# A change to a kernel

A Trainium2 kernel in raw Bass. Each change is traced through the code before it is run; then its result is given, and at the end why.

## The inputs

From the reference program:

~~~python
kernel_name = 'mk_adj_preln_d4_adj_r2_de0d44'
~~~

The reference program's inputs, by name, type and shape:

~~~text
x: float32 [2048, 256]
adj: float32 [2048, 2048]
L0_gnn_weight: float32 [256, 256]
L0_gnn_bias: float32 [256]
L2_gnn_W: float32 [256, 1024]
L2_gnn_a: float32 [4, 512, 1]
L3_gnn_weight: float32 [256, 256]
~~~

## The kernel

This version passes the check below. Parts that the changes do not touch are left out, as marked.

~~~python
from contextlib import ExitStack
import concourse.bass as bass
from concourse import mybir
F32 = mybir.dt.float32
F16 = mybir.dt.float16
ALU = mybir.AluOpType
ACT = mybir.ActivationFunctionType
AX_X = mybir.AxisListType.X
RMAX = bass.bass_isa.ReduceOp.max
P = 128
KB = 1024
ADJ_SCALE = 256.0
H_SCALE = 16.0
W_SCALE = 16.0
# ... lines 15 to 17 left out
SLOPE = 0.01
def gnn_stack(nc, x_d, adj_d, w0_d, b0_d, w2_d, a2_d, w3_d, out_d):
    N, D = x_d.shape
    NB = N // P
    DC = D // P
    HEADS = a2_d.shape[0]
    HD = HEADS * D
    DE = D + 1
    DS = D + 2
    QB = 4
    NQ = NB // QB
    HALF = N // 2
    HBK = NB // 2
    TG = 4
    SLOTS = 6
    HALVES = 2 * NB
    XP = NB // 4
# ... lines 35 to 40 stand in the diff
        def sb(name, shape, dt):
            return ctx.enter_context(nc.sbuf_tensor(name, shape, dt))
        def sem(name):
            return ctx.enter_context(nc.semaphore(name))
        x = sb("x", [P, NB, D], F32)
        ident = sb("ident", [P, P], F32)
# ... lines 47 to 62 left out
        amax = sb("amax", [P, 4], F32)
        row_n = sb("row_n", [P, 2, 4], F32)
        cnt = sb("cnt", [P, NB], F32)
        c_row = sb("c_row", [P, NB], F32)
# ... lines 67 to 77 left out
        def view(off, shape, dt):
            size = 4 if dt == F32 else 2
            n = 1
            for s in shape:
                n *= s
            words = (n * size + 3) // 4
            v = arena[:, off // 4:off // 4 + words]
            if dt == F16:
                v = v.bitcast(F16)
            if len(shape) == 1:
                return v
            names = " ".join("abcd"[:len(shape)])
            return v.rearrange(f"p ({names}) -> p {names}", **{"abcd"[k]: s for k, s in enumerate(shape)})
        nat = view(0, [NB, 2, NB, P], F16)
# ... lines 92 to 103 left out
        h1_hi = view(H1, [NB, DS], F16)
        h1_lo = view(H1 + NB * DS * 2, [NB, D], F16)
        STG = 162 * KB
        slots = [view(STG + 4 * KB * k, [HALF], F32) for k in range(5)] + [view(G0 + 12 * KB, [HALF], F32)]
        LN = 178 * KB
        ln_relu = view(LN, [2, D], F32)
        nat_max = view(LN + 2 * KB, [N], F16)
        HT = HEADS * NB * DS * 2
# ... lines 112 to 127 stand in the diff
        ht_hi = view(0, [HEADS, NB, DS], F16)
        ht_lo = view(HT, [HEADS, NB, DS], F16)
        PR = 2 * HT
# ... lines 131 to 133 left out
        U = PR + 16 * KB
        u_bc = view(U, [HEADS, N], F32)
        RING3 = U + 32 * KB
# ... lines 137 to 140 left out
        bat_tail = view(PR + 2 * KB, [2, 2 * DC, P], F16)
        head_out = view(RING3 + 28 * KB, [QB, D], F32)
        xw = view(RING3 + 32 * KB, [NB, D], F16)
        up_t = view(RING3 + 32 * KB, [P], F32)
# ... lines 145 to 157 stand in the diff
            if i < 2:
                return adjt_early[i].rearrange("p (g m) -> p g m", g=QB)
            g = TG * ((i - 2) % 4)
            return e_in[:, :, g:g + TG, :].rearrange("p r j n -> p r (j n)")
# ... lines 162 to 165 left out
        ps = ctx.enter_context(nc.psum_tensor("ps", [P, 8, 512], F32))
# ... lines 167 to 170 left out
        w3_in = sem("w3_in")
        w2_in = sem("w2_in")
# ... lines 173 to 179 stand in the diff
        deg_done = sem("deg_done")
        max_made = sem("max_made")
# ... lines 182 to 203 left out
        y_ps = sem("y_ps")
        y_taken = sem("y_taken")
# ... lines 206 to 210 left out
        h1_lo_done = sem("h1_lo_done")
        ones_col = sem("ones_col")
# ... lines 213 to 228 stand in the diff
        c_done = sem("c_done")
        ve2 = sem("ve2")
# ... lines 231 to 237 left out
        wa_part = sem("wa_part")
        w2_hi_done = sem("w2_hi_done")
        w2_lo_done = sem("w2_lo_done")
# ... lines 241 to 268 left out
        adjt_in = [sem(f"adjt_in{k}") for k in range(6)]
# ... lines 270 to 280 left out
        def _(sp):
# ... lines 282 to 284 left out
            def load_x(p):
                sp.dma_start(x[:, XP * p:XP * p + XP, :], x_rows[:, XP * p:XP * p + XP, :]).then_inc(x_in[p], 16)
            for p in range(4):
                load_x(p)
            sp.dma_start(w0_f, w0_d.rearrange("(c p) d -> p c d", p=P)).then_inc(w0_in, 16)
            for n in range(SLOTS):
                load_half(n)
            for n in range(SLOTS, HALVES):
                sp.wait_ge(nat_lo_done, n - SLOTS + 1)
                load_half(n)
# ... lines 295 to 344 stand in the diff
                        sp.dma_start(e_in[:, r, TG * g:TG * g + TG, :].rearrange("p j n -> p (j n)"),
                                     adjt_dram[QB * q + r][:, TG * g * P:(TG * g + TG) * P]
                                     ).then_inc(e_loaded[g], 16)
            sp.wait_ge(l1_ps, NB)
            load_e(0)
            sp.wait_ge(ut_done, 1)
            sp.dma_start(u_dram.rearrange("t h n -> (t h) n"), up_t[0:HEADS * NB, :]).then_inc(u_out, 16)
            sp.wait_ge(u_out, 16)
            for h in range(HEADS):
# ... lines 354 to 369 stand in the diff
            def store_out(t):
                sp.wait_ge(o_done, t + 1)
                sp.dma_start(out_rows[t], x[:, t, :]).then_inc(out_sent, 16)
            for i in range(6, NB):
                sp.wait_ge(at3_lo_done, i - 3)
# ... lines 375 to 379 left out
            sp.wait_ge(out_sent, 16 * NB)
        @block.gpsimd
        def _(pool):
# ... lines 383 to 401 left out
            for p in range(4):
                nc.gpsimd.dma_start(x[:, XP * p:XP * p + XP, :],
                                    b0_d.partition_broadcast(P).unsqueeze(1).broadcast_to([P, XP, D]),
                                    accum_op=ALU.add).then_inc(bias_in[p], 16)
# ... lines 406 to 413 left out
            def inverse_count(t):
                pool.wait_ge(counted, t + 1)
                nc.gpsimd.tensor_scalar(cnt[:, t:t + 1], cnt[:, t:t + 1], NORM_EPS ** 2, None, ALU.max
                                        ).then_inc(floored, 1)
# ... lines 418 to 441 stand in the diff
            pe.wait_ge(consts, 4)
            def turn_w3():
                pe.wait_ge(w3_signed, 1)
                for c in range(DC):
# ... lines 446 to 500 left out
            def layer0(t):
                if t >= 4:
                    pe.wait_ge(y_taken, t - 3)
                bank = ACC0[t % 4]
                for j in range(NB):
                    mm(ps[:, bank, 0:D], nat[:, t, 0, j, :], g_hi[:, j, :], start=(j == 0), stop=False)
                    mm(ps[:, bank, 0:D], nat[:, t, 0, j, :], g_lo[:, j, :], start=False, stop=False)
                    ins = mm(ps[:, bank, 0:D], nat[:, t, 1, j, :], g_hi[:, j, :], start=False,
                             stop=(j == NB - 1))
                ins.then_inc(y_ps, 1)
            for j in range(NB):
                pe.wait_ge(g_lo_done, j + 1)
                s, e = (j == 0), (j == NB - 1)
                for b in range(2):
                    mm(ps[:, ACC0[b], 0:D], nat[:, b, 0, j, :], g_hi[:, j, :], start=s, stop=False)
                    mm(ps[:, ACC0[b], 0:D], nat[:, b, 0, j, :], g_lo[:, j, :], start=False, stop=False)
# ... lines 517 to 544 stand in the diff
                    j = TG * g + a
# ... lines 546 to 554 stand in the diff
                b = t % 2
                pe.wait_ge(h2_hi_done, t + 1)
# ... lines 557 to 564 left out
            def scores(t):
                pe.wait_ge(h2_t_done, t + 1)
                n = 0
                for ha, wb in ((0, wa_hi), (0, wa_lo), (1, wa_hi)):
                    for c in range(DC):
                        ins = mm(ps[:, 7, t * 2 * HEADS:(t + 1) * 2 * HEADS],
                                 h2_t[:, ha * DC + c, t * P:(t + 1) * P], wb[:, c, :], start=(n == 0),
                                 stop=(n == 5), skip_group_check=True)
# ... lines 573 to 585 stand in the diff
                    if g == 3 and t >= 2:
                        if t == 2:
# ... lines 588 to 601 left out
            pe.wait_ge(w2_lo_done, 4)
            pe.wait_ge(l1_taken, NB - 1)
            h2_transposes(NB - 2)
            ht_block(0)
            scores(NB - 2)
            pe.wait_ge(l1_taken, NB)
# ... lines 608 to 614 stand in the diff
            ht_block(2, (1,))
            pe.wait_ge(dmax_spread, 1)
            nc.tensor.transpose(ps[:, 7, 384:384 + HEADS], dmax_rows[0:HEADS, :], ident[0:HEADS, 0:HEADS]
# ... lines 618 to 623 left out
            nc.tensor.transpose(ps[0:HEADS * NB, 7, 0:P], up_i[:, :, :].rearrange("p t h -> p (t h)"),
                                ident[:, :]).then_inc(ut_ps, 1)
            for t in range(4, NB):
                ht_block(t)
            def head_products(q, head, first):
                b = head % 2
                group = q * HEADS + head
                for j in range(NB):
# ... lines 632 to 645 left out
                    slot = j % 4
                    for r in range(QB):
                        if j == 0 and not (first and head < 2):
                            pe.wait_ge(head_scaled, (group - 2) * QB + r + 1)
                        bank = HEAD_BANK[b] + r
                        hi = p_hi[:, slot, r * P:(r + 1) * P]
# ... lines 652 to 710 left out
        def _(act):
# ... lines 712 to 718 left out
            def h0_relu(t):
# ... lines 720 to 724 left out
                nc.scalar.activation(hrelu[:, t % 2, :], x[:, t, :], ACT.Relu, bias=neg_shift[:, t:t + 1],
                                     scale=rstd[:, t:t + 1]).then_inc(relu0, 1)
# ... lines 727 to 732 left out
            def hw_copy(t):
                act.wait_ge(hw_ps, t + 1)
                nc.scalar.activation(hw[:, t, :], ps[:, 2 + t % 2, 0:D], copy,
                                     scale=1.0 / (H_SCALE * W_SCALE)).then_inc(hw_done, 1)
# ... lines 737 to 754 left out
            for t in range(NB):
# ... lines 756 to 758 left out
                nc.scalar.activation(g_hi[:, t, :], hw[:, t, :], copy,
                                     scale=dinv_in[:, t:t + 1]).then_inc(g_hi_done, 1)
            def h1_high(t):
                act.wait_ge(relu1, t + 1)
# ... lines 763 to 782 stand in the diff
                act.wait_ge(relu2, t + 1)
                act.wait_ge(rs2, t + 1)
                nc.scalar.activation(h2_hi[:, b, :], h2_relu[:, b, :], copy, scale=row_n[:, b, 2:3]
                                     ).then_inc(h2_hi_done, 1)
            def h2_turned(t):
                act.wait_ge(h2_t_ps, t + 1)
# ... lines 789 to 844 stand in the diff
                                 scale=SLOPE).then_inc(exps, 1)
            act.wait_ge(exps, 1)
            nc.scalar.activation(w_j[:, :, :].rearrange(flat), w_j[:, :, :].rearrange(flat), ACT.Exp,
                                 scale=1.0 - SLOPE).then_inc(exps, 1)
            act.wait_ge(up_arg, 1)
# ... lines 850 to 858 stand in the diff
                                         ps[:, (2 * t + h // 2) % HT_RING, (h % 2) * D:(h % 2 + 1) * D], copy,
                                         scale=vp_j[:, t, h:h + 1]).then_inc(ht_hi_done, 1)
# ... lines 861 to 864 left out
            nc.scalar.activation(up_t[0:HEADS * NB, :], ps[0:HEADS * NB, 7, 0:P], copy).then_inc(ut_done, 1)
            def first_high(j):
                act.wait_ge(p_done, j + 1)
# ... lines 868 to 875 stand in the diff
            def scale_head(group, b, r):
                if r == 0:
                    act.wait_ge(inv_done, group + 1)
                    if group > 0:
                        act.wait_ge(head_added, 16 * group)
                nc.scalar.activation(head_out[:, r, :], ps[:, HEAD_BANK[b] + r, 0:D], copy,
                                     scale=inv_l[:, b, r:r + 1]).then_inc(head_scaled, 1)
            def hold(r, k):
                nc.scalar.activation(held_act[:, 2 * r + k:2 * r + k + 1], neg_half[:, 0:1], copy)
            def binary_input(part, q, r, ba):
                t = QB * q + r
                n = 3 * t
                if part == 1:
# ... lines 889 to 892 left out
                    nc.scalar.activation(ba[:, r, :], x[:, t, :], copy, scale=-1.0 / D,
                                         accum_out=neg_mean[:, r:r + 1]).then_inc(ba_chain, 1)
# ... lines 895 to 911 left out
            def at3_high(i, part, parts=4):
                k = (4 + i) % 8
                if part == 0:
                    if i < 2:
                        act.wait_ge(adjt_in[4 + i], 16)
                        if i == 1:
                            act.wait_ge(at3_lo_done, 1)
                    else:
                        act.wait_ge(adjt_in[(i - 2) % 4], 16 * ((i - 2) // 4 + 1))
                    if i == 2:
                        act.wait_ge(at3_lo_done, 2)
                    if i == 3:
                        act.wait_ge(head_added, 16 * (NQ * HEADS - 1))
                        act.wait_ge(xw_done, 2 * (NQ - 1))
                    if i >= 8:
                        act.wait_ge(o_ps, i - 7)
                high = at3[:, k, 0, :, :].rearrange("p (g j) n -> p g (j n)", g=QB)
# ... lines 929 to 935 stand in the diff
                head = 2 * hp + b
                group = q * HEADS + head
                for j in range(EARLY if first else 0, NB):
# ... lines 939 to 942 left out
                    nc.scalar.activation(p_hi[:, j % 4, :], prob[:, j % 4, :], copy).then_inc(p_hi_done, 1)
# ... lines 944 to 948 left out
                    if q > 0 and head == 0 and j < 4:
                        exp_adj(q, 8 + j)
                    if q > 0 and head == 0 and 6 <= j < 10:
# ... lines 952 to 959 stand in the diff
                        for part in ((1,) if j % 2 == 0 else (2, 3)):
                            binary_input(part, q - 1, (j - 8) // 2, ba_loop)
# ... lines 962 to 986 left out
        def _(dve):
# ... lines 988 to 1045 left out
            for t in range(NB):
                dve.wait_ge(g_hi_done, t + 1)
                v.scalar_tensor_tensor(g_lo[:, t, :], hw[:, t, :], dinv_in[:, t:t + 1], g_hi[:, t, :],
                                       ALU.mult, ALU.subtract).then_inc(g_lo_done, 1)
            dve.wait_ge(dinv_done, len(DINV_PIECES))
            v.tensor_scalar(dinv_out[:, :], dinv_in[:, :], 2.0 ** -16, None, ALU.mult).then_inc(dinv_scaled, 1)
            dve.wait_ge(dinv_scaled, 1)
            dve.wait_ge(g_lo_done, NB)
            v.memset(h1_hi[:, :, D:DE], H_SCALE).then_inc(ones_col, 1)
            v.memset(nat_max, 0.0).then_inc(max_made, 1)
            CHAIN0 = 2
            def h1_low(t, b):
                dve.wait_ge(h1_hi_done, t + 1)
# ... lines 1059 to 1068 stand in the diff
                    dve.wait_ge(bias_in[t // XP], 16)
                dve.wait_ge(y_ps, t + 1)
                v.scalar_tensor_tensor(x[:, t, :], ps[:, ACC0[t % 4], 0:D], dinv_out[:, t:t + 1], x[:, t, :],
                                       ALU.mult, ALU.add).then_inc(y_taken, 1)
                if t >= 1:
                    h1_low(t - 1, 1 - b)
                dve.wait_ge(y_taken, t + 1)
                hold(0 + 2 * b)
                v.bn_stats(stats[:, b, :], x[:, t, :]).then_inc(dl, 1)
                dve.wait_ge(dl, CHAIN0 * t + 1)
                hold(1 + 2 * b)
                v.bn_aggr(mean_var[:, b, :], stats[:, b, :]).then_inc(dl, 1)
                dve.wait_ge(dl, CHAIN0 * t + 2)
                v.tensor_scalar(var_eps[:, t:t + 1], mean_var[:, b, 1:2], LN_EPS, H_SCALE ** -2,
                                ALU.add, ALU.mult).then_inc(ve1, 1)
                v.tensor_scalar(ln_relu[:, b, :], x[:, t, :], mean_var[:, b, 0:1], 0.0, ALU.subtract,
                                ALU.max).then_inc(relu1, 1)
            def w2_a(c, heads):
                for h in heads:
                    for side in range(2):
                        k = side * HEADS + h
                        v.tensor_tensor_reduce(wa_junk[:, k, :], w2_f[:, c, h * D:(h + 1) * D],
                                               a_bc[:, (2 * h + side) * D:(2 * h + side + 1) * D],
                                               W_SCALE, 0.0, ALU.mult, ALU.add, wa[:, c, k:k + 1]
                                               ).then_inc(wa_part, 1)
            def w2_a_parts():
# ... lines 1095 to 1143 stand in the diff
                                       ALU.mult, ALU.add).then_inc(l1_taken, 1)
            def row_norm(t):
                b = t % 2
                rn = row_n[:, b, :]
                dve.wait_ge(l1_taken, t + 1)
# ... lines 1149 to 1156 left out
            def h2_low(t):
                b = t % 2
                dve.wait_ge(h2_hi_done, t + 1)
                if t >= 2:
                    dve.wait_ge(h2_t_ps, t - 1)
# ... lines 1162 to 1177 stand in the diff
                    if t == 1:
                        dve.wait_ge(w2_hi_done, 1)
                    c, half = (t - 1) // 2, (t - 1) % 2 * 512
                    v.scalar_tensor_tensor(w2_lo[:, c, half:half + 512], w2_f[:, c, half:half + 512], W_SCALE,
                                           w2_hi[:, c, half:half + 512], ALU.mult, ALU.subtract
                                           ).then_inc(w2_lo_done, 1)
# ... lines 1184 to 1196 left out
            v.tensor_tensor(w_j[:, :, :], sd[:, :, HEADS:2 * HEADS], dmax_bc, ALU.subtract).then_inc(d_shift, 1)
            link(v.tensor_tensor(up_i[:, :, :], sd[:, :, 0:HEADS], dmax_bc, ALU.add))
            v.tensor_scalar(up_i[:, :, :], up_i[:, :, :], 0.0, None, ALU.max).then_inc(up_arg, 1)
# ... lines 1200 to 1207 stand in the diff
                                   ALU.mult, ALU.subtract).then_inc(ht_ones, 1)
            def numerators(q, h, j, step):
                if h == 0:
                    dve.wait_ge(e_exp, NB * q + j + 1)
                v.scalar_tensor_tensor(prob[:, j % 4, :].rearrange("p (r n) -> p r n", r=QB),
                                       u_bc[:, h, q * (QB * P):(q + 1) * (QB * P)
                                            ].rearrange("p (r n) -> p r n", r=QB),
                                       w_j[:, j, h:h + 1], e_in[:, :, j, :], ALU.max, ALU.mult).then_inc(p_done, 1)
# ... lines 1216 to 1241 left out
            def head_inverse(group, b):
                dve.wait_ge(p_used, (group + 1) * NB)
                v.tensor_scalar(inv_l[:, b, :], ps[:, HEAD_BANK[b]:HEAD_BANK[b] + QB, D], float(HEADS), None, ALU.mult
                                ).then_inc(sum4, 1)
                dve.wait_ge(sum4, group + 1)
                v.reciprocal(inv_l[:, b, :], inv_l[:, b, :]).then_inc(inv_done, 1)
            def at3_low(i, part, parts=4):
                k = (4 + i) % 8
                if part == 0:
                    dve.wait_ge(at3_hi_done, i + 1)
                high = at3[:, k, 0, :, :].rearrange("p (g j) n -> p g (j n)", g=QB)
                low = at3[:, k, 1, :, :].rearrange("p (g j) n -> p g (j n)", g=QB)
# ... lines 1254 to 1260 stand in the diff
                for h in range(HEADS):
                    group = q * HEADS + h
# ... lines 1263 to 1265 left out
                    for j in range(early, NB):
                        step = group * NB + j
                        if j == 4 and not (first and h == 0):
                            head_inverse(group - 1, (h + 1) % 2)
# ... lines 1270 to 1277 stand in the diff
            head_inverse(NQ * HEADS - 1, 1)
            dve.wait_ge(inv_done, NQ * HEADS)
            dve.wait_ge(head_added, 16 * (NQ * HEADS - 1))
            for r in range(QB):
                t = NB - QB + r
                v.scalar_tensor_tensor(x[:, t, :], ps[:, HEAD_BANK[1] + r, 0:D], inv_l[:, 1, r:r + 1], x[:, t, :],
                                       ALU.mult, ALU.add).then_inc(head_scaled, 1)
# ... lines 1285 to 1297 left out
def kernel(**inputs):
# ... lines 1299 to 1304 left out
    for name in _INS:
        a = _np.ascontiguousarray(inputs[name])
        arrays[f"in_{name}_dram"] = a
        args.append(nc.dram_tensor(f"in_{name}_dram", a.shape, _mybir.dt.from_np(a.dtype),
                                   kind="ExternalInput").ap())
    args.append(nc.dram_tensor("out_dram", _OUT[0], _mybir.dt.from_np(_np.dtype(_OUT[1])),
                               kind="ExternalOutput").ap())
# ... lines 1312 to 1314 left out
~~~

## The check

Each version is built for the chip and then run in the instruction-level simulator with its race detector on. The run must end, and the outputs must be finite and agree with the reference within bounds. A version can fail by a data race, a semaphore race, a deadlock, NaN or inf, wrong values, a read of memory that it has not written, or a refusal by the build. The simulator fills memory that was never written with NaN and refuses most reads of bytes that still belong to an earlier tile.

## Change 1, to the kernel above

~~~diff
--- before.py
+++ after.py
@@ -35,6 +35,7 @@
     x_rows = x_d.rearrange("(t p) d -> p t d", p=P)
     out_rows = out_d.rearrange("(t p) d -> t p d", p=P)
     adj_rows = adj_d.rearrange("(t p) n -> t p n", p=P)
+    nat_dram = nc.dram_tensor("adj_parts", (NB * P, 2, N), F16, kind="Internal").ap()
     adjt_dram = nc.dram_tensor("adj_t", (NB, P, N), F32, kind="Internal").ap()
     u_dram = nc.dram_tensor("u_rows", (NB, HEADS, P), F32, kind="Internal").ap()
     with ExitStack() as ctx:
@@ -112,16 +113,15 @@
         H2T = 2 * HT + 48 * KB
         mask = view(0, [2, N], F16)
         inc = view(8 * KB, [2, N], F32)
-        inc_nat = view(56 * KB, [2, 2, N], F16)
-        w2_f = view(24 * KB, [DC, HD], F32)
-        a_bc = view(32 * KB, [HEADS * 2 * D], F32)
-        rows = [view(off, [N], F32) for off in (STG, STG + 8 * KB, 40 * KB, 48 * KB)]
-        wa_junk = view(64 * KB, [2 * HEADS, D], F32)
-        inc_parts = view(72 * KB, [3, 2, NB, P], F16)
-        adjt_out = view(96 * KB, [2, NB, P], F32)
-        h2_hi = view(32 * KB, [2, D], F16)
-        h2_lo = view(33 * KB, [2, D], F16)
-        h2_relu = view(34 * KB, [2, D], F32)
+        inc_nat = [view(off, [2, N], F16) for off in (24 * KB, 48 * KB)]
+        inc_parts = [view(off, [2, NB, P], F16) for off in (32 * KB, 56 * KB, 88 * KB, 96 * KB, 104 * KB)]
+        rows = [view(off, [N], F32) for off in (STG, STG + 8 * KB, 40 * KB)]
+        a_bc = view(64 * KB, [HEADS * 2 * D], F32)
+        h2_hi = view(64 * KB, [2, D], F16)
+        h2_lo = view(65 * KB, [2, D], F16)
+        h2_relu = view(66 * KB, [2, D], F32)
+        w2_f = view(72 * KB, [DC, HD], F32)
+        wa_junk = view(80 * KB, [2 * HEADS, D], F32)
         h2_t = view(H2T, [2 * DC, N], F16)
         w2_hi = view(H2T + 16 * KB, [DC, HD], F16)
         w2_lo = view(H2T + 20 * KB, [DC, HD], F16)
@@ -145,13 +145,19 @@
         dmax_rows = view(RING3 + 33 * KB, [P], F32)
         dmax_top = view(RING3 + 34 * KB, [1], F32)
         e_in = view(RING3 + 40 * KB, [QB, NB, P], F32)
+        turn_l1 = view(72 * KB, [2, 2, QB, TG * P], F16)
+        turn_l2 = view(RING3 + 8 * KB, [2, 2, QB, TG * P], F16)
         adjt_early = [view(RING3 + 8 * KB * (k + 1), [N], F32) for k in range(2)]
-        COUNTS = (3, 4, 9, 11)
+        COUNTS = (1, 2, 8, 9, 11, 13)
+        FILLS = (3, 4, 10, 11, 13)
+        HIGHS = (4, 7, 11, 12, 15)
+        LOWS = (5, 8, 12, 14)
+        AHEAD = 5
+        SENT = ((0, 1), (1, 3), (3, 5), (5, 8), (8, 11), (11, NB))
         EARLY = 4
         E_EARLY = 8
-        ACC = (0, 2)
+        ACC = (1, 3, 4, 5)
         ACC0 = (0, 2, 6, 7)
-        ADJ_BANK = (4, 5, 1, 3)
         HEAD_BANK = (4, 0)
         HT_RING = 7
         def adjt_slot(i):
@@ -173,7 +179,8 @@
         consts = sem("consts")
         ident_zero = sem("ident_zero")
         slot_in = [sem(f"slot_in{k}") for k in range(SLOTS)]
-        rows_in = [sem(f"rows_in{k}") for k in range(4)]
+        rows_in = [sem(f"rows_in{k}") for k in range(3)]
+        nat_sent = [sem(f"nat_sent{k}") for k in range(6)]
         bias_in = [sem(f"bias_in{p}") for p in range(4)]
         nat_hi_done = sem("nat_hi_done")
         nat_lo_done = sem("nat_lo_done")
@@ -213,16 +220,16 @@
         amax_part = sem("amax_part")
         amax_all = sem("amax_all")
         amax_neg = sem("amax_neg")
-        t_ps = sem("t_ps")
-        masked = sem("masked")
+        signed = sem("signed")
         counted = sem("counted")
         floored = sem("floored")
         filled = sem("filled")
         inc_hi_done = sem("inc_hi_done")
         inc_lo_done = sem("inc_lo_done")
-        inc_in = [sem(f"inc_in{k}") for k in range(3)]
-        adjt_copied = sem("adjt_copied")
-        adjt_sent = [sem(f"adjt_sent{b}") for b in range(2)]
+        inc_in = [sem(f"inc_in{k}") for k in range(5)]
+        turned = [sem(f"turned{b}") for b in range(2)]
+        wide_hi = sem("wide_hi")
+        wide = [sem(f"wide{g}") for g in range(NB // TG)]
         l1_ps = sem("l1_ps")
         l1_taken = sem("l1_taken")
         dm = sem("dm")
@@ -295,50 +302,66 @@
                 if n == SLOTS + 4:
                     sp.dma_start(w3_f, w3_d.rearrange("(c p) d -> p c d", p=P)).then_inc(w3_in, 16)
             def load_rows(t):
-                sp.dma_start(rows[t % 4], adj_rows[t]).then_inc(rows_in[t % 4], 16)
-            def store_adjt(t):
-                b = t % 2
-                sp.wait_ge(adjt_copied, 4 * t + 4)
-                sp.dma_start(adjt_dram[t], adjt_out[:, b, :, :].rearrange("p j n -> p (j n)")
-                             ).then_inc(adjt_sent[b], 16)
+                sp.dma_start(rows[t % 3], adj_rows[t]).then_inc(rows_in[t % 3], 16)
+            def reload_rows(t):
+                sp.wait_ge(filled, t - 2)
+                load_rows(t)
             def turn_inc(t):
                 sp.wait_ge(inc_lo_done, t + 1)
-                if t >= 3:
-                    sp.wait_ge(l1_ps, t - 2)
+                if t >= AHEAD:
+                    sp.wait_ge(l1_ps, t - AHEAD + 1)
                 for part in range(2):
-                    sp.dma_start_transpose(out=inc_parts[:, t % 3, part, :, :], in_=inc_nat[:, t % 2, part, :]
-                                           ).then_inc(inc_in[t % 3], 16)
+                    sp.dma_start_transpose(out=inc_parts[t % AHEAD][:, part, :, :], in_=inc_nat[t % 2][:, part, :]
+                                           ).then_inc(inc_in[t % AHEAD], 16)
+            def turn_adj(n):
+                q, g = n // TG, n % TG
+                if n >= 2:
+                    sp.wait_ge(wide[(n - 2) % TG], 16 * ((n - 2) // TG + 1))
+                slot = (turn_l1 if q == 0 else turn_l2)[:, n % 2]
+                for part in range(2):
+                    sp.dma_start_transpose(out=slot[:, part, :, :],
+                                           in_=nat_dram[TG * P * g:TG * P * (g + 1), part, QB * P * q:QB * P * (q + 1)]
+                                           ).then_inc(turned[n % 2], 16)
             sp.wait_ge(nat_lo_done, HALVES)
             for t in range(2):
                 load_rows(t)
-            sp.wait_ge(y_ps, 5)
-            sp.wait_ge(max_made, 6)
+            for k, (lo, hi) in enumerate(SENT):
+                for b in range(lo, hi):
+                    sp.dma_start(nat_dram[b * P:(b + 1) * P], nat[:, b, :, :, :].rearrange("p a j n -> p a (j n)")
+                                 ).then_inc(nat_sent[k], 16)
+            reload_rows(3)
+            reload_rows(4)
+            sp.wait_ge(y_ps, 6)
+            sp.wait_ge(max_made, 7)
+            sp.wait_ge(nat_sent[3], 48)
+            load_rows(2)
+            sp.wait_ge(nat_sent[2], 32)
+            turn_inc(0)
+            sp.wait_ge(y_ps, 8)
+            turn_inc(1)
+            sp.wait_ge(y_ps, 10)
+            sp.wait_ge(max_made, 11)
+            sp.wait_ge(nat_sent[4], 48)
             sp.dma_start(w2_f, w2_d.rearrange("(c p) m -> p c m", p=P)).then_inc(w2_in, 16)
             sp.dma_start(a_bc, a2_d.rearrange("h e o -> (h e o)").partition_broadcast(P)
                          ).then_inc(w2_in, 16)
-            sp.wait_ge(y_ps, 7)
-            sp.wait_ge(max_made, 8)
-            for t in range(2, 4):
-                load_rows(t)
-            sp.wait_ge(y_ps, 10)
-            turn_inc(0)
-            sp.wait_ge(y_ps, 11)
-            turn_inc(1)
-            for t in range(4, NB):
-                sp.wait_ge(t_ps, 4 * (t - 4) + 4)
-                load_rows(t)
-                store_adjt(t - 4)
-                turn_inc(t - 2)
-            store_adjt(NB - 4)
-            turn_inc(NB - 2)
-            store_adjt(NB - 3)
-            turn_inc(NB - 1)
-            for t in range(NB - 2, NB):
-                store_adjt(t)
+            reload_rows(5)
+            reload_rows(6)
+            sp.wait_ge(nat_sent[5], 80)
+            for t in range(2, NB):
+                if t < AHEAD:
+                    sp.wait_ge(y_ps, 10 + t)
+                turn_inc(t)
+                if t + 5 < NB:
+                    reload_rows(t + 5)
+            sp.wait_ge(w2_lo_done, 4)
+            for k in range(5):
+                sp.wait_ge(nat_sent[k], 16 * (SENT[k][1] - SENT[k][0]))
+            for n in range(QB):
+                turn_adj(n)
             def load_e(q):
-                for b in range(2):
-                    sp.wait_ge(adjt_sent[b], 16 * 2 * (q + 1))
                 for g in range(NB // TG):
+                    sp.wait_ge(wide[g], 16 * (q + 1))
                     if q > 0:
                         sp.wait_ge(p_done, (q - 1) * HEADS * NB + (HEADS - 1) * NB + TG * (g + 1))
                     for r in range(QB):
@@ -354,16 +377,19 @@
                 sp.dma_start(u_bc[:, h, :].rearrange("p (t n) -> p t n", t=NB),
                              u_dram[:, h, :].partition_broadcast(P)).then_inc(u_in[h], 16)
             sp.wait_ge(ht_ps, 2 * NB)
-            for i in range(2):
-                sp.dma_start(adjt_early[i], adjt_dram[i]).then_inc(adjt_in[4 + i], 16)
             for q in range(1, NQ):
+                for g in range(TG):
+                    turn_adj(QB * q + g)
+                if q == NQ - 1:
+                    for g in range(TG):
+                        sp.wait_ge(wide[g], 16 * NQ)
+                    for i in range(2):
+                        sp.dma_start(adjt_early[i], adjt_dram[i]).then_inc(adjt_in[4 + i], 16)
                 load_e(q)
             def load_adjt(i):
                 k = (i - 2) % 4
                 sp.dma_start(adjt_slot(i), adjt_dram[i].rearrange("p (g m) -> p g m", g=QB)
                              ).then_inc(adjt_in[k], 16)
-            for b in range(2):
-                sp.wait_ge(adjt_sent[b], 16 * NB // 2)
             for k in range(4):
                 sp.wait_ge(p_done, NQ * HEADS * NB - NB + TG * (k + 1))
                 load_adjt(2 + k)
@@ -418,24 +444,48 @@
                 pool.wait_ge(floored, t + 1)
                 nc.gpsimd.tensor_tensor(c_row[:, t:t + 1], cnt[:, t:t + 1], neg_half[:, 0:1], ALU.pow
                                         ).then_inc(c_done, 1)
+            def wide_rows(n):
+                q, g = n // TG, n % TG
+                return adjt_dram[QB * q:QB * (q + 1), :, TG * P * g:TG * P * (g + 1)].rearrange("r p m -> p r m")
+            def turned_slot(n):
+                return (turn_l1 if n < QB else turn_l2)[:, n % 2]
+            def widen_high(n):
+                pool.wait_ge(turned[n % 2], 32 * (n // 2 + 1))
+                nc.gpsimd.dma_start(wide_rows(n), turned_slot(n)[:, 0, :, :]).then_inc(wide_hi, 16)
+            def add_low(n):
+                pool.wait_ge(wide_hi, 16 * (n + 1))
+                nc.gpsimd.dma_start(wide_rows(n), turned_slot(n)[:, 1, :, :], accum_op=ALU.add
+                                    ).then_inc(wide[n % TG], 16)
             for t in range(NB):
                 inverse_root1(t)
-                if t == HBK - 1:
-                    pool.wait_ge(amax_part, 1)
-                    nc.gpsimd.partition_all_reduce(amax[:, 1:2], amax[:, 0:1], P, RMAX).then_inc(amax_all, 1)
                 if t in COUNTS:
                     inverse_count(COUNTS.index(t))
+            pool.wait_ge(amax_part, 1)
+            nc.gpsimd.partition_all_reduce(amax[:, 1:2], amax[:, 0:1], P, RMAX).then_inc(amax_all, 1)
             for t in range(NB):
-                if t + 4 < NB:
-                    inverse_count(t + 4)
+                if t + 6 < NB:
+                    inverse_count(t + 6)
                 if t >= 1:
                     inverse_root2(t - 1)
+                if t == NB - 1:
+                    widen_high(0)
             inverse_root2(NB - 1)
+            add_low(0)
+            for n in range(1, QB):
+                widen_high(n)
+                add_low(n)
+            for n in range(QB, QB + 2):
+                widen_high(n)
+                add_low(n)
             for group in range(NQ * HEADS - 1):
                 q = group // HEADS
                 pool.wait_ge(head_scaled, (group + 1) * QB)
                 nc.gpsimd.dma_start(x[:, QB * q:QB * (q + 1), :], head_out[:, :, :], accum_op=ALU.add
                                     ).then_inc(head_added, 16)
+                for n in range(QB + 2 + 2 * group, QB + 4 + 2 * group):
+                    if n < NQ * TG:
+                        widen_high(n)
+                        add_low(n)
         @block.tensor
         def _(pe):
             mm = nc.tensor.matmul
@@ -517,28 +567,15 @@
                     ins = mm(ps[:, ACC0[b], 0:D], nat[:, b, 1, j, :], g_hi[:, j, :], start=False, stop=e)
                     if e:
                         ins.then_inc(y_ps, 1)
-            for t in range(2, NB - 4):
+            for t in range(2, NB):
                 layer0(t)
-            def transpose_group(t, g):
-                n = 4 * t + g
+            def products1(t, g):
+                parts = inc_parts[t % AHEAD]
+                bank = ACC[t % 4]
                 if g == 0:
-                    pe.wait_ge(rows_in[t % 4], 16 * (t // 4 + 1))
-                if n >= 4:
-                    pe.wait_ge(adjt_copied, n - 3)
-                for a in range(TG):
-                    col = (TG * g + a) * P
-                    ins = nc.tensor.transpose(ps[:, ADJ_BANK[n % 4], a * P:(a + 1) * P],
-                                              rows[t % 4][:, col:col + P], ident[:, :])
-                ins.then_inc(t_ps, 1)
-            def products1(t, g):
-                b = t % 3
-                bank = ACC[t % 2]
-                if g == 0:
-                    pe.wait_ge(inc_in[b], 32 * (t // 3 + 1))
-                    if t < 2:
-                        pe.wait_ge(y_taken, NB - 3 + t)
-                    else:
-                        pe.wait_ge(l1_taken, t - 1)
+                    pe.wait_ge(inc_in[t % AHEAD], 32 * (t // AHEAD + 1))
+                    if t >= 4:
+                        pe.wait_ge(l1_taken, t - 3)
                 if t == 0 and g == 0:
                     pe.wait_ge(ones_col, 1)
                 for a in range(TG):
@@ -546,9 +583,9 @@
                     if t == 0:
                         pe.wait_ge(h1_lo_done, j + 1)
                     s, e = (j == 0), (j == NB - 1)
-                    mm(ps[:, bank, 0:DE], inc_parts[:, b, 0, j, :], h1_hi[:, j, 0:DE], start=s, stop=False)
-                    mm(ps[:, bank, 0:D], inc_parts[:, b, 0, j, :], h1_lo[:, j, :], start=False, stop=False)
-                    ins = mm(ps[:, bank, 0:DE], inc_parts[:, b, 1, j, :], h1_hi[:, j, 0:DE], start=False, stop=e)
+                    mm(ps[:, bank, 0:DE], parts[:, 0, j, :], h1_hi[:, j, 0:DE], start=s, stop=False)
+                    mm(ps[:, bank, 0:D], parts[:, 0, j, :], h1_lo[:, j, :], start=False, stop=False)
+                    ins = mm(ps[:, bank, 0:DE], parts[:, 1, j, :], h1_hi[:, j, 0:DE], start=False, stop=e)
                 if g == NB // TG - 1:
                     ins.then_inc(l1_ps, 1)
             def h2_transposes(t):
@@ -573,13 +610,8 @@
                         n += 1
                 ins.then_inc(sd_ps, 1)
             pe.wait_ge(deg_copied, 1)
-            for g in range(NB // TG):
-                layer0(NB - 4 + g)
-                transpose_group(0, g)
             for t in range(NB):
                 for g in range(NB // TG):
-                    if t + 1 < NB:
-                        transpose_group(t + 1, g)
                     products1(t, g)
                     if g == 1 and t >= 2:
                         h2_transposes(t - 2)
@@ -608,7 +640,6 @@
             ht_block(1)
             h2_transposes(NB - 1)
             scores(NB - 1)
-            pe.wait_ge(adjt_copied, 4 * NB)
             ht_block(2, (0,))
             pe.wait_ge(dmax_part, 1)
             nc.tensor.transpose(ps[0:HEADS, 7, 256:256 + P], dmax[:, :], ident[:, :]).then_inc(dmax_t_ps, 1)
@@ -763,20 +794,18 @@
                 act.wait_ge(rs1, t + 1)
                 nc.scalar.activation(h1_hi[:, t, 0:D], ln_relu[:, t % 2, :], copy, scale=rstd[:, t:t + 1]
                                      ).then_inc(h1_hi_done, 1)
-            def adj_t_group(t, g):
-                n = 4 * t + g
-                act.wait_ge(t_ps, n + 1)
-                if g == 0 and t >= 2:
-                    act.wait_ge(adjt_sent[t % 2], 16 * (t // 2))
-                nc.scalar.activation(adjt_out[:, t % 2, TG * g:TG * g + TG, :].rearrange("p j n -> p (j n)"),
-                                     ps[:, ADJ_BANK[n % 4], :], copy).then_inc(adjt_copied, 1)
             def inc_high(t):
                 act.wait_ge(filled, t + 1)
-                if t >= 2:
-                    act.wait_ge(inc_in[(t - 2) % 3], 32 * ((t - 2) // 3 + 1))
                 if t == 0:
-                    act.wait_ge(y_ps, HBK)
-                nc.scalar.activation(inc_nat[:, t % 2, 0, :], inc[:, t % 2, :], copy, scale=ADJ_SCALE
+                    act.wait_ge(y_ps, 4)
+                    act.wait_ge(nat_sent[2], 32)
+                elif t == 1:
+                    act.wait_ge(y_ps, 7)
+                    act.wait_ge(max_made, 8)
+                    act.wait_ge(nat_sent[3], 48)
+                else:
+                    act.wait_ge(inc_in[(t - 2) % AHEAD], 32 * ((t - 2) // AHEAD + 1))
+                nc.scalar.activation(inc_nat[t % 2][:, 0, :], inc[:, t % 2, :], copy, scale=ADJ_SCALE
                                      ).then_inc(inc_hi_done, 1)
             def h2_high(t):
                 b = t % 2
@@ -789,56 +818,52 @@
                 nc.scalar.activation(h2_t[:, :, t * P:(t + 1) * P],
                                      ps16(6)[:, 0:2 * DC * P].rearrange("p (a n) -> p a n", a=2 * DC), copy
                                      ).then_inc(h2_t_done, 1)
+            def sign(t):
+                act.wait_ge(rows_in[t % 3], 16 * (t // 3 + 1))
+                if t == 0:
+                    act.wait_ge(y_ps, 1)
+                    act.wait_ge(max_made, 2)
+                    act.wait_ge(nat_sent[0], 16)
+                if t >= 2:
+                    act.wait_ge(filled, t - 1)
+                nc.scalar.activation(mask[:, t % 2, :], rows[t % 3], ACT.Sign).then_inc(signed, 1)
             def count(t):
-                act.wait_ge(masked, t + 1)
-                nc.scalar.activation(mask[:, t % 2, :], mask[:, t % 2, :], copy, accum_out=cnt[:, t:t + 1]
+                act.wait_ge(signed, t + 1)
+                nc.scalar.activation(mask[:, t % 2, :], mask[:, t % 2, :], ACT.Relu, accum_out=cnt[:, t:t + 1]
                                      ).then_inc(counted, 1)
-            for t in range(NB - 4):
+            for t in range(NB):
                 h1_high(t)
                 if t in COUNTS:
+                    sign(COUNTS.index(t))
                     count(COUNTS.index(t))
-                if t == HBK:
-                    inc_high(0)
-            act.wait_ge(y_ps, NB - 3)
-            adj_t_group(0, 0)
-            h1_high(NB - 4)
-            adj_t_group(0, 1)
-            act.wait_ge(wa_part, 4 * HEADS)
-            inc_high(1)
-            h1_high(NB - 3)
-            inc_high(2)
-            adj_t_group(0, 2)
-            h1_high(NB - 2)
-            adj_t_group(0, 3)
-            adj_t_group(1, 0)
-            h1_high(NB - 1)
+                if t in HIGHS:
+                    inc_high(HIGHS.index(t))
+            act.wait_ge(nat_sent[5], 80)
             for t in range(NB):
-                for g in range(NB // TG):
-                    if t + 1 < NB and (t, g) != (0, 0):
-                        adj_t_group(t + 1, g)
-                    if g == 0 and t + 4 < NB:
-                        count(t + 4)
-                    if g == 1 and t + 3 < NB:
-                        inc_high(t + 3)
-                    if t == 0 and g == 2:
-                        act.wait_ge(w2_in, 32)
-                        act.wait_ge(y_ps, NB)
-                        nc.scalar.activation(w2_hi, w2_f, copy, scale=W_SCALE).then_inc(w2_hi_done, 1)
-                    if g == 2 and t >= 2:
-                        h2_turned(t - 2)
-                    if g == 3 and t >= 1:
-                        h2_high(t - 1)
+                if t + 6 < NB:
+                    sign(t + 6)
+                if t >= 2:
+                    h2_turned(t - 2)
+                if t + 6 < NB:
+                    count(t + 6)
+                if t >= 1:
+                    h2_high(t - 1)
+                if t + 5 < NB:
+                    inc_high(t + 5)
+                if t == 0:
+                    act.wait_ge(w2_in, 32)
+                    act.wait_ge(y_ps, NB)
+                    nc.scalar.activation(w2_hi, w2_f, copy, scale=W_SCALE).then_inc(w2_hi_done, 1)
             def exp_adj(q, j):
                 if j % TG == 0:
                     act.wait_ge(e_loaded[j // TG], 16 * QB * (q + 1))
-                nc.scalar.activation(e_in[:, :, j, :], e_in[:, :, j, :], ACT.Exp, bias=amax[:, 2:3]
+                nc.scalar.activation(e_in[:, :, j, :], e_in[:, :, j, :], ACT.Exp, bias=amax[:, 2:3],
+                                     scale=1.0 / ADJ_SCALE
                                      ).then_inc(e_exp, 1)
             act.wait_ge(amax_neg, 1)
             h2_turned(NB - 2)
             h2_high(NB - 1)
             h2_turned(NB - 1)
-            for j in range(4):
-                exp_adj(0, j)
             act.wait_ge(d_shift, 1)
             flat = "p t h -> p (t h)"
             nc.scalar.activation(vp_j[:, :, :].rearrange(flat), w_j[:, :, :].rearrange(flat), ACT.Exp,
@@ -850,9 +875,6 @@
             nc.scalar.activation(up_i[:, :, :].rearrange(flat), up_i[:, :, :].rearrange(flat), ACT.Exp,
                                  scale=-(1.0 - SLOPE)).then_inc(exps, 1)
             def ht_high(t):
-                if t == 0:
-                    for b in range(2):
-                        act.wait_ge(adjt_sent[b], 16 * NB // 2)
                 for h in range(HEADS):
                     act.wait_ge(ht_ps, 2 * t + h // 2 + 1)
                     nc.scalar.activation(ht_hi[:, h, t, 0:D],
@@ -868,8 +890,8 @@
                 nc.scalar.activation(p_hi[:, j, :], prob[:, j, :], copy).then_inc(p_hi_done, 1)
             for t in range(2, NB):
                 ht_high(t)
-                if 4 <= t < E_EARLY:
-                    exp_adj(0, t)
+                if 5 <= t < 5 + E_EARLY:
+                    exp_adj(0, t - 5)
                 if t in (11, 12):
                     first_high(2 * (t - 11))
                     first_high(2 * (t - 11) + 1)
@@ -929,7 +951,7 @@
                 source = adjt_slot(i)
                 if parts > 1:
                     high, source = high[:, part, :], source[:, part, :]
-                ins = nc.scalar.activation(high, source, copy, scale=ADJ_SCALE)
+                ins = nc.scalar.activation(high, source, copy)
                 if part == parts - 1:
                     ins.then_inc(at3_hi_done, 1)
             def head_high(q, hp, b, first, norms=False, turns=False):
@@ -952,8 +974,8 @@
                         exp_adj(q, 6 + j)
                     if q + 1 < NQ and head == HEADS - 1 and j >= 8:
                         exp_adj(q + 1, j - 8)
-                    if q in (1, 2) and head == 2 and j < 4:
-                        at3_high(q - 1, j)
+                    if q == NQ - 1 and head >= 2 and j < 4:
+                        at3_high(head - 2, j)
                     if q == NQ - 1 and head == HEADS - 1 and j >= 12:
                         at3_high(2, j - 12)
                     if norms and j >= 8:
@@ -1059,10 +1081,9 @@
                 v.scalar_tensor_tensor(h1_lo[:, t, :], ln_relu[:, b, :], rstd[:, bass.ds(t, 1)],
                                        h1_hi[:, t, 0:D], ALU.mult, ALU.subtract).then_inc(h1_lo_done, 1)
             def maxima(t):
-                for m in range(2):
-                    dve.wait_ge(max_made, 2 * t + m + 1)
-                    v.tensor_tensor(nat_max, nat_max, nat[:, 2 * t + m, 0, :, :].rearrange("p a n -> p (a n)"),
-                                    ALU.max).then_inc(max_made, 1)
+                dve.wait_ge(max_made, t + 1)
+                v.tensor_tensor(nat_max, nat_max, nat[:, t, 0, :, :].rearrange("p a n -> p (a n)"), ALU.max
+                                ).then_inc(max_made, 1)
             def layer0(t):
                 b = t % 2
                 if t % XP == 0:
@@ -1095,49 +1116,39 @@
                 dve.wait_ge(wa_part, 4 * HEADS)
                 link(v.tensor_copy(wa_hi[:, :, :], wa[:, :, :]))
                 v.tensor_tensor(wa_lo[:, :, :], wa[:, :, :], wa_hi[:, :, :], ALU.subtract).then_inc(wa_done, 1)
-            def make_mask(t):
-                dve.wait_ge(rows_in[t % 4], 16 * (t // 4 + 1))
-                v.tensor_scalar(mask[:, t % 2, :], rows[t % 4], 0.0, None, ALU.is_gt).then_inc(masked, 1)
             def fill(t):
                 dve.wait_ge(c_done, t + 1)
-                v.scalar_tensor_tensor(inc[:, t % 2, :], mask[:, t % 2, :], c_row[:, t:t + 1], rows[t % 4],
+                if t < 2:
+                    dve.wait_ge(nat_sent[1], 32)
+                v.scalar_tensor_tensor(inc[:, t % 2, :], mask[:, t % 2, :], c_row[:, t:t + 1], rows[t % 3],
                                        ALU.mult, ALU.add).then_inc(filled, 1)
             def inc_low(t):
                 dve.wait_ge(inc_hi_done, t + 1)
-                v.scalar_tensor_tensor(inc_nat[:, t % 2, 1, :], inc[:, t % 2, :], ADJ_SCALE, inc_nat[:, t % 2, 0, :],
+                v.scalar_tensor_tensor(inc_nat[t % 2][:, 1, :], inc[:, t % 2, :], ADJ_SCALE, inc_nat[t % 2][:, 0, :],
                                        ALU.mult, ALU.subtract).then_inc(inc_lo_done, 1)
             for t in range(NB):
-                if t < HBK:
-                    maxima(t)
+                maxima(t)
                 layer0(t)
-                if t == HBK - 1:
-                    dve.wait_ge(max_made, NB + 1)
-                    v.tensor_reduce(amax[:, 0:1], nat_max, AX_X, ALU.max).then_inc(amax_part, 1)
-                if t == HBK + 1:
-                    dve.wait_ge(amax_all, 1)
-                    v.tensor_scalar(amax[:, 2:3], amax[:, 1:2], -1.0 / ADJ_SCALE, None, ALU.mult
-                                    ).then_inc(amax_neg, 1)
-                if t in (4, 5, 10):
-                    fill((4, 5, 10).index(t))
-                if t in COUNTS:
-                    make_mask(COUNTS.index(t))
-                if t in (9, 13):
-                    inc_low((9, 13).index(t))
-                if HBK <= t < HBK + 4:
-                    if t == HBK:
+                if t in FILLS:
+                    fill(FILLS.index(t))
+                if t in LOWS:
+                    inc_low(LOWS.index(t))
+                if t in (11, 13, 14, 15):
+                    k = (11, 13, 14, 15).index(t)
+                    if k == 0:
                         dve.wait_ge(w2_in, 32)
-                    k = t - HBK
                     w2_a(k // 2, (2 * (k % 2), 2 * (k % 2) + 1))
-                if t == NB - 4:
-                    w2_a_parts()
+            w2_a_parts()
             h1_low(NB - 1, 1)
+            dve.wait_ge(max_made, NB + 1)
+            v.tensor_reduce(amax[:, 0:1], nat_max, AX_X, ALU.max).then_inc(amax_part, 1)
             CHAIN1 = 3
             def after(t, k, ins):
                 ins.then_inc(dm, 1)
                 dve.wait_ge(dm, CHAIN1 * t + k)
             def row_sums(t):
                 rn = row_n[:, t % 2, :]
-                bank = ACC[t % 2]
+                bank = ACC[t % 4]
                 dve.wait_ge(l1_ps, t + 1)
                 after(t, 1, v.reciprocal(rn[:, 0:1], ps[:, bank, D:DE]))
                 v.scalar_tensor_tensor(x[:, t, :], ps[:, bank, 0:D], rn[:, 0:1], x[:, t, :],
@@ -1162,16 +1173,17 @@
                 v.scalar_tensor_tensor(h2_lo[:, b, :], h2_relu[:, b, :], row_n[:, b, 2:3], h2_hi[:, b, :],
                                        ALU.mult, ALU.subtract).then_inc(h2_lo_done, 1)
             for t in range(NB):
-                if t + 2 < NB:
-                    inc_low(t + 2)
                 if t >= 1:
                     row_sums(t - 1)
-                if t + 3 < NB:
-                    fill(t + 3)
-                if t >= 1:
                     row_norm(t - 1)
                 if t + 4 < NB:
-                    make_mask(t + 4)
+                    inc_low(t + 4)
+                if t + 5 < NB:
+                    fill(t + 5)
+                if t == 5:
+                    dve.wait_ge(amax_all, 1)
+                    v.tensor_scalar(amax[:, 2:3], amax[:, 1:2], -1.0 / ADJ_SCALE, None, ALU.mult
+                                    ).then_inc(amax_neg, 1)
                 if t >= 1:
                     h2_low(t - 1)
                 if 1 <= t <= 4:
@@ -1200,8 +1212,6 @@
             dve.wait_ge(exps, 3)
             v.tensor_scalar(up_i[:, :, :], up_i[:, :, :], P_SCALE, None, ALU.mult).then_inc(scaled_u, 1)
             v.tensor_scalar(w_j[:, :, :], w_j[:, :, :], P_SCALE, None, ALU.mult).then_inc(scaled_w, 1)
-            for b in range(2):
-                dve.wait_ge(adjt_sent[b], 16 * NB // 2)
             vp_cols = vp_j[:, :, :].rearrange("p t h -> p h t")
             link(v.tensor_scalar(ht_hi[:, :, :, D], vp_cols, H_SCALE * W_SCALE, None, ALU.mult))
             v.scalar_tensor_tensor(ht_lo[:, :, :, D], vp_cols, H_SCALE * W_SCALE, ht_hi[:, :, :, D],
@@ -1254,7 +1264,7 @@
                 source = adjt_slot(i)
                 if parts > 1:
                     high, low, source = high[:, part, :], low[:, part, :], source[:, part, :]
-                ins = v.scalar_tensor_tensor(low, source, ADJ_SCALE, high, ALU.mult, ALU.subtract)
+                ins = v.tensor_tensor(low, source, high, ALU.subtract)
                 if part == parts - 1:
                     ins.then_inc(at3_lo_done, 1)
             def quarter(q, first):
@@ -1270,8 +1280,8 @@
                         numerators(q, h, j, step)
                         if not (first and h == 0 and j == early):
                             low_part((j - 1) % NB, step - 1)
-                        if q in (1, 2) and h == 2 and 8 <= j < 12:
-                            at3_low(q - 1, j - 8)
+                        if q == NQ - 1 and h >= 2 and 4 <= j < 8:
+                            at3_low(h - 2, j - 4)
             for q in range(NQ):
                 quarter(q, q == 0)
             low_part(NB - 1, NQ * HEADS * NB - 1)
~~~

### Trace

1. Diff inventory, in order.
- `nat_dram` is added as an internal F16 tensor.
- Arena views move: `inc_nat`, `inc_parts` (five), `rows` (three), `a_bc`, `h2_*`, `w2_f`, `wa_junk`. `turn_l1`/`turn_l2` are added, and the schedules `COUNTS`, `FILLS`, `HIGHS`, `LOWS`, `AHEAD`, `SENT` are set.
- `ACC` becomes (1, 3, 4, 5), and `ADJ_BANK` goes.
- Semaphores `nat_sent`, `signed`, `turned`, `wide_hi`, `wide` come in. `adjt_sent`, `adjt_copied`, `t_ps` go.
- SP stores nat, reloads rows, transposes inc and `nat_dram`, and `load_e` waits on `wide`.
- Pool gains `widen_high`/`add_low`, some of them inside the `head_added` loop.
- PE loses `transpose_group` and the `y_taken` wait of `products1`.
- ACT gains `sign` and new orders, the exp scale, and moved `at3_high`.
- DVE has one maxima per block, moved fills, and an unscaled `at3_low`.

2. Sizes. The views and loops fit NB = 16, D = 256, HEADS = 4, so nat is 16 blocks of 8 KB at 0 to 128 KB. HT = 33024 bytes, H2T = RING3 = 115200, U = 82432.

3. Is nat overwritten too early?
- `mask` (block 0) waits `y_ps` 1, `max_made` 2, `nat_sent[0]` 16.
- `inc` (blocks 1, 2): `fill(0)` runs at DVE t=3 after `layer0(3)` and waits `nat_sent[1]` 32.
- `inc_nat[0]` (block 3) waits `y_ps` 4 and `nat_sent[2]`. It has no `max_made` wait, but `h1_high(4)` ahead of it needs `relu1` 5, issued after `maxima(4)` waited `max_made` 5. Closed.
- `inc_nat[1]` (block 6) waits `y_ps` 7, `max_made` 8, `nat_sent[3]` 48.
- `rows[2]` (block 5) waits `y_ps` 6, `max_made` 7, `nat_sent[3]`.
- `inc_parts` occupy blocks 4, 7, 11, 12, 13. `turn_inc(2)` waits `y_ps` 12, `nat_sent[5]` 80 and `inc_lo_done` 3, raised at DVE t=12 after `max_made` 13. Closed.
- `w2_f`, `a_bc` (blocks 9, 8) wait `y_ps` 10, `max_made` 11, `nat_sent[4]` 48. `wa_junk` (block 10) follows `w2_in` and `layer0(11)`.

4. Ring counts. `reload_rows(t)` waits `filled` t-2, so fill t-3 has left that slot. `sign(t)` waits `filled` t-1. `turn_inc(5)` waits `l1_ps` 1. `inc_high(7)` waits `inc_in[0]` 64, which needs `turn_inc(5)`, whose own waits are `inc_lo_done` 6 and `l1_ps` 1. The first and a middle trip advance.

5. Does the new transpose give the old layout? The matmul use `nat[:, t, 0, j, :]` against `g_hi[:, j, :]` implies nat[p,b,j,n] = adj[jP+p, bP+n], although the filling lines are left out. For n = (q, g), `slot[p', r, a*128+pm]` is then adj[(4q+r)P+pm, (4g+a)P+p'], exactly what `adjt_dram[4q+r]` held. The values are 256 times larger, and `scale=1.0 / ADJ_SCALE` in `exp_adj` and the scale-free `at3_high`/`at3_low` match.

6. PSUM. `products1(4)` reuses bank 1 after `l1_taken` 1. `ht_block(0)` takes banks 0 and 1 after `l1_taken` 15, when tile 12 has left bank 1. `ht_block(2, (0,))` takes bank 4 after `l1_taken` 16. The dropped `y_taken` wait guarded banks 0 and 2, which `products1` no longer uses.

7. Widening DMAs. They are issued from Pool, where the Trainium skill's DMA page puts both casts and accumulation. It does not say whether one DMA may do both. `add_low(n)` waits `wide_hi` 16(n+1), so it follows the plain write to the same bytes, as that page requires. `turned[n % 2]` gets 32 per n, and `turn_adj(n)` waits for the `wide` of n-2, so slots and counts are ordered.

8. Can Pool's queue stall against SP's? SP runs, for q = 1..3, `turn_adj(4q..4q+3)` then `load_e(q)`. `load_e(q)` waits `p_done` (q-1)·64 + 48 + 4(g+1), ending at 64 for q=1 and 128 for q=2. So `turn_adj(8)` is issued only after `p_done` 64, and `turn_adj(12)` only after `p_done` 128.
Pool, at loop index group, issues the x accumulate (`head_added`) and then handles n = 6+2·group and 7+2·group.
- group 0: n = 6, 7. Their turns wait on `wide` of n = 4, 5, done before the loop. Proceeds.
- group 1: n = 8, 9. Pool blocks until `p_done` 64, with `head_added` at 32. Group 3 products wait `head_scaled` (3-2)·4+r+1, group 1's scaling, which needs `head_added` 16. `scale_head(2)` needs 32. Both are available, so `p_done` reaches 64 and this block opens.
- group 2: n = 10, 11. `turn_adj(10)` waits `wide[0]` 48 (n=8), done. Proceeds.
- group 3: accumulate, `head_added` reaches 64, then `widen_high(12)`: `pool.wait_ge(turned[n % 2], 32 * (n // 2 + 1))` is `turned[0]` ≥ 224. That includes the 32 from `turn_adj(12)`.

9. Following group 3. `turn_adj(12)` sits behind `load_e(2)`, whose last wait is `p_done` 128, the final numerators of group 7 (q=1, h=3).
- PE's group 7 at j=0 runs `pe.wait_ge(head_scaled, (group - 2) * QB + r + 1)`, i.e. 21 for r=0, which is group 5's scaling.
- ACT's `scale_head(5, …)` runs `act.wait_ge(head_added, 16 * group)`, i.e. 80, five accumulates, groups 0 to 4.
- Group 4's accumulate sits on Pool behind `widen_high(12)`.

10. Could group 7's numerators finish without PE? `prob[:, j % 4, :]` and `p_hi` have four slots, so 16 numerators cannot all be produced while PE has consumed none of that group. The exact slot wait in `numerators`' neighbourhood is left out, but without it slots would be overwritten. ACT, itself held at `scale_head(5)`, also makes no further `p_hi`. No other instruction raises `turned[0]` or issues group 4's accumulate. The cycle is Pool → SP → DVE `p_done` → PE/ACT → `head_added` → Pool, whatever the timings.

11. Remaining places. `adjt_early` shares bytes with `turn_l2` and waits all `wide` at 64 first. `turn_l1` (72 to 88 KB) is released before `u_bc`, because `load_e(0)` waits all four `wide`. Both close.

12. Weighing. The combined cast and accumulate in `add_low` is a small build risk. The left-out views in PR are a small unknown. The wait cycle of steps 8 to 10 holds on every schedule. The run is expected to stop in quarter q=1 with Pool on `turned[0]`, SP on `p_done` and ACT on `head_added` 80.

Verdict before the run: it deadlocks (chance of passing: 6 in 100).

### Result

The version deadlocked.

~~~text
DeadlockException: Deadlock detected!
simulate(): machine quiescent with 18 timeline(s) still parked — deadlock:
  core 0 I-10953: parked on SemWait { wait: SyncWait { sync_type: semaphore, id: 225, ant_name: Some("p_hi_done"), wait_mode: sem_ge_imm, wait_value: Some(102), wait_reg: None }, receive_overhead_ns: 7 }
  core 0 I-330: parked on SemWait { wait: SyncWait { sync_type: semaphore, id: 224, ant_name: Some("p_done"), wait_mode: sem_ge_imm, wait_value: Some(116), wait_reg: None }, receive_overhead_ns: 0 }
  core 0 I-5087: parked on SemWait { wait: SyncWait { sync_type: semaphore, id: 225, ant_name: Some("p_hi_done"), wait_mode: sem_ge_imm, wait_value: Some(102), wait_reg: None }, receive_overhead_ns: 12 }
[cut]
~~~

## Trying a fix

Steps 8 to 10 found this fault. Semaphore `p_done` 116 is `load_e(2)` at g=0, and `p_hi_done` 102 is group 6, j=5, likely behind `scale_head(5)`. A repair has to place group 5's accumulate ahead of `widen_high(12)`; Pool's loop alone sets that order.

~~~diff
--- before.py
+++ after.py
@@ -483,6 +483,6 @@
                 nc.gpsimd.dma_start(x[:, QB * q:QB * (q + 1), :], head_out[:, :, :], accum_op=ALU.add
                                     ).then_inc(head_added, 16)
-                for n in range(QB + 2 + 2 * group, QB + 4 + 2 * group):
-                    if n < NQ * TG:
+                for n in range(QB + 2, NQ * TG):
+                    if group == (n - QB - 2) // 2 + (2 if n >= 3 * QB else 0):
                         widen_high(n)
                         add_low(n)
~~~

Blocks 12 and 13 now follow group 5's accumulate, 14 and 15 group 6's. `p_done` 128 needs `scale_head(6)`, hence `head_added` 96, which is then already issued; `widen_high(8)` after group 1 has the same relation to `p_done` 64, and the run passed it. All ten remaining blocks are still handled once, in order. The first `exp_adj(3, 0)` comes in group 11, later than the widening. Wrong values or a race in quarter 3 could still appear. Chance of passing: 83 in 100.

The patched version passed the check.

The patched version passed in the simulator and was not run on a chip. The patch cures the fault: only the group at which blocks 12 to 15 are widened changes, and every block is still widened once. SP's order is kept, so `turn_adj(12)` still stands behind `p_done` 128. The forecast's "has to" is too strong: by the printed waits, issuing `turn_adj(12)` to `turn_adj(15)` on SP ahead of `load_e(2)` would break the cycle too (not run). The forecast's "`p_done` 128 needs `scale_head(6)`" rests on that call's place in ACT's queue, which is left out.

## Why change 1 failed

The rule comes from the code: each queue meets its waits in order, so a wait on Pool also holds back every accumulate behind it. Before the change, Pool's loop held only the `head_scaled` wait and the accumulate, and no trip waited for a transpose from SP's queue. A chip would hang as well, since no increment can arrive (not run).

The trace in hindsight. The verdict was right. Steps 8 and 9 decided it: `turned[0]` 224, `head_added` 64 against 80, and SP behind `load_e(2)`. Step 9 follows `load_e(2)` to its last wait, 128, and PE's group 7; the run stops earlier on the same cycle, at the first wait, in group 6. Step 10 leaned on a slot wait that is left out; the printed parked values, `p_done` 116 and `p_hi_done` 102, fit its conclusion, while Pool's wait on `turned[0]` and ACT's on `head_added` are not among the printed lines. The patched version keeps the combined cast and accumulate of `add_low` and the layout of step 5, so both doubts of step 12 and the layout inference close for the simulator.

To carry over. When a wait is added to a queue that also raises a semaphore others need, work out which later increment of that queue the wait depends on, through the other queues' own waits. In a loop, check every trip: here group 1 opens and group 3 does not.
